# A change to a kernel

A Trainium2 kernel in raw Bass. Each change is traced through the code before it is run; then its result is given, and at the end why.

## The inputs

From the reference program:

~~~python
kernel_name = 'mk_perceiver_d2_seqx_r4_2e2080'
~~~

The reference program's inputs, by name, type and shape:

~~~text
x: float32 [1, 256, 512]
ctx_2048: float32 [1, 4096, 512]
L0_xattn_Wq: float32 [512, 512]
L0_xattn_Wk: float32 [512, 512]
L0_xattn_Wv: float32 [512, 512]
L0_attn_Wq: float32 [512, 512]
L0_attn_bq: float32 [512]
L0_attn_Bq: float32 [16, 512]
L0_attn_Aq: float32 [512, 16]
L0_attn_Wk: float32 [512, 512]
L0_attn_bk: float32 [512]
L0_attn_Bk: float32 [16, 512]
L0_attn_Ak: float32 [512, 16]
L0_attn_Wv: float32 [512, 512]
L0_attn_bv: float32 [512]
L0_attn_Bv: float32 [16, 512]
L0_attn_Av: float32 [512, 16]
L0_attn_Wo: float32 [512, 512]
L0_attn_bo: float32 [512]
L0_attn_Bo: float32 [16, 512]
L0_attn_Ao: float32 [512, 16]
L0_ffn_gate_w: float32 [16, 512]
L0_ffn_w_gate: float32 [16, 512, 352]
L0_ffn_w_up: float32 [16, 512, 352]
L0_ffn_w_down: float32 [16, 352, 512]
L0_ffn_ws_gate: float32 [512, 704]
L0_ffn_ws_up: float32 [512, 704]
L0_ffn_ws_down: float32 [704, 512]
L1_xattn_wq: float32 [512, 512]
L1_xattn_bq: float32 [512]
L1_xattn_wkv: float32 [1024, 512]
L1_xattn_bkv: float32 [1024]
L1_xattn_wp: float32 [512, 512]
L1_xattn_bp: float32 [512]
L1_attn_wq: float32 [512, 512]
L1_attn_wk: float32 [512, 128]
L1_attn_wv: float32 [512, 128]
L1_attn_wo: float32 [512, 512]
L1_ffn_wg: float32 [32, 512]
L1_ffn_w1: float32 [32, 512, 192]
L1_ffn_v1: float32 [32, 512, 192]
L1_ffn_w2: float32 [32, 192, 512]
~~~

## The kernel

This version passes the check below. Parts that the changes do not touch are left out, as marked.

~~~python
from contextlib import ExitStack
import concourse.bass as bass
import numpy as np
from concourse import mybir
F32 = mybir.dt.float32
F32R = mybir.dt.float32r
F16 = mybir.dt.float16
BF16 = mybir.dt.bfloat16
I32 = mybir.dt.int32
ALU = mybir.AluOpType
ACT = mybir.ActivationFunctionType
AX = mybir.AxisListType.X
P = 128
D = 512
NC = D // P
L = 256
NT = L // P
M = 4096
MT = M // P
LN_EPS = 1e-5
ROUND = 12582912.0
class Shared:
    pass
def stage_setup(nc, ctx, A):
    g = Shared()
    g.x = ctx.enter_context(nc.sbuf_tensor("x_res", [P, NT, D], F32))
    g.xn = ctx.enter_context(nc.sbuf_tensor("x_norm", [P, NT, D], F32))
    g.xnT = ctx.enter_context(nc.sbuf_tensor("x_norm_T", [P, NC, L], F32))
    g.ident = ctx.enter_context(nc.sbuf_tensor("ident", [P, P], F32))
    g.ident16 = ctx.enter_context(nc.sbuf_tensor("ident16", [P, P], F16))
    g.ones = ctx.enter_context(nc.sbuf_tensor("ones", [P, P], F32))
    g.zeros = ctx.enter_context(nc.sbuf_tensor("zeros", [P, 512], BF16))
# ... lines 33 to 39 stand in the diff
    cleared = ctx.enter_context(nc.semaphore("ident_cleared"))
    made = ctx.enter_context(nc.semaphore("ident_made"))
    with nc.semaphore("first_of_stages") as first:
        g.stage_semaphores = range(first.num, 256)
    with nc.Block() as block:
        @block.sync
        def _(sp):
            sp.dma_start(g.x[:, :, :], A["x"]).then_inc(loaded, 16)
            sp.wait_ge(loaded, 16)
        @block.gpsimd
        def _(pool):
# ... lines 51 to 55 left out
            pool.affine_select(out=g.ident[:, :], in_=g.ident[:, :], compare_op=ALU.not_equal, fill=1.0,
                               base=0, pattern=[[-1, P]], channel_multiplier=1).then_inc(made, 1)
# ... lines 58 to 71 stand in the diff
                if i:
                    sp.sem_clear(g.stage_semaphores)
                prefetch(sp)
            @block.vector
            def _(dve):
# ... lines 77 to 79 left out
                for t in range(NT):
                    dve.bn_aggr(mv[:, t, :], stats[:, t, :]).then_inc(g.step, 1)
                dve.wait_ge(g.step, 2 * NT * (i + 1))
                dve.tensor_scalar(veps[:, :], mv[:, :, 1], LN_EPS, None, ALU.add).then_inc(g.var_ready, 1)
                dve.wait_ge(g.rstd_ready, i + 1)
# ... lines 85 to 98 stand in the diff
                        last = pe.transpose(g.bank[c // 2][:, (c % 2) * L + t * P:(c % 2) * L + (t + 1) * P],
                                            g.xn[:, t, c * P:(c + 1) * P], g.ident[:, :])
                    if c % 2:
# ... lines 102 to 108 stand in the diff
    with nc.Block() as block:
        @block.sync
        def _(sp):
            sp.dma_start(out, g.x[:, :, :]).then_inc(stored, 16)
            sp.wait_ge(stored, 16)
XH = 32
XHD = D // XH
# ... lines 116 to 135 stand in the diff
    return pe.matmul(out, a[0], b[1], start=False, stop=stop, skip_group_check=True)
RSQRT_STEPS = 10
def rsqrt(dve, y, x, t, done, count):
    dve.tensor_scalar(y.bitcast(I32), x.bitcast(I32), -0.5, 1597463007.0, ALU.mult, ALU.add).then_inc(done, 1)
    for i in range(3):
# ... lines 141 to 143 left out
        dve.scalar_tensor_tensor(out=t, in0=t, scalar=-0.5, in1=x, op0=ALU.mult, op1=ALU.mult).then_inc(done, 1)
        dve.wait_ge(done, count + 3 * i + 3)
        dve.scalar_tensor_tensor(out=y, in0=t, scalar=1.5, in1=y, op0=ALU.add, op1=ALU.mult).then_inc(done, 1)
# ... lines 147 to 152 stand in the diff
            return ctx.enter_context(nc.sbuf_tensor("x0_" + name, shape, dt))
        def sem(name):
            return ctx.enter_context(nc.semaphore("x0_" + name))
        HH, HP, HG = XH // 2, XH // 4, XH // 8
        HW = HH * XHD
        STEPS = 2 * MT
        SLOTS = 4
        K_STEPS = RSQRT_STEPS + 2
        q_rows = sb("q_rows", [P, XP, L], F16)
        w_raw = sb("w_raw", [P, NC, 2 * D], F32)
        w_hi = sb("w_hi", [P, NC, 2 * D], F32R)
        w_lo = sb("w_lo", [P, NC, 2 * D], F32R)
        ctx_raw = sb("ctx_raw", [P, SLOTS, NC * P], F32)
        ctx_loaded = [sem(f"ctx_loaded{n}") for n in range(SLOTS)]
        wq = sb("wq", [P, NC, D], F32)
        wq_loaded = sem("wq_loaded")
# ... lines 169 to 188 left out
        ctx_hi = sb("ctx_hi", [P, SLOTS, NC * P], F32R)
        ctx_lo = sb("ctx_lo", [P, SLOTS, NC * P], F32R)
# ... lines 191 to 197 left out
        k_stack = sb("k_stack", [P, 2, HH, 4, XHD], F16)
# ... lines 199 to 205 stand in the diff
            sem(n) for n in ("q_projected", "q_squared", "q_step", "q_stacked", "q_turned", "q_placed",
                             "w_rounded", "w_split"))
        (ctx_hi_ready, ctx_split, consts_ready, k_projected, v_projected, k_squared, k_copied, k_step, k_scaled,
         k_stacked, vals_ready, scores_ready, probs_ready, pv_done, acc_taken) = (
             sem(n) for n in (
                 "ctx_hi_ready", "ctx_split", "consts_ready", "k_projected", "v_projected", "k_squared", "k_copied",
# ... lines 212 to 217 stand in the diff
        acc, s_bank, kv_bank, spare_bank = g.bank[0:2], g.bank[2:6], g.bank[6], g.bank[7]
        k_part, v_part = kv_bank[:, 0:HW], kv_bank[:, HW:2 * HW]
        def turns(eng, body, rounds=MT // SLOTS - 1):
# ... lines 221 to 230 left out
        with nc.Block() as block:
            @block.sync
            def _(sp):
# ... lines 234 to 246 left out
                for n in range(2):
# ... lines 248 to 256 stand in the diff
            @block.gpsimd
            def _(pool):
                pool.memset(vals[:, :, :, XHD:XHD + 1], 1.0).then_inc(consts_ready, 1)
# ... lines 260 to 402 left out
            def _(dve):
# ... lines 404 to 468 left out
                for b in (1, 3):
                    dve.wait_ge(q_turned, b + 1)
# ... lines 471 to 476 stand in the diff
                        split_ctx(n + 4, s)
                    if at == MT:
                        dve.wait_ge(pv_done, 4 * MT + HG)
                        dve.tensor_copy(oT[:, 2:4, :].rearrange("p a n -> p (a n)"), acc[1]).then_inc(acc_taken, 1)
                    if s % 2 == 0 and at + 3 < STEPS:
# ... lines 482 to 487 stand in the diff
                turns(dve, body, MT // SLOTS - 2)
        with nc.Block() as block:
            @block.scalar
            def _(act):
                for b in range(2):
                    act.activation(oT[:, 4 + 2 * b:6 + 2 * b, :].rearrange("p a n -> p (a n)"), acc[b],
                                   ACT.Copy).then_inc(oT_ready, 1)
# ... lines 495 to 520 left out
def attention_core(nc, g, tag, pairs, scale, q_of, k_of, pv_of, mask, outT):
    LAG, TAKE_LAG, S_BANKS, SLOTS = 4, 2, 4, 5
    items = pairs * NT
    with ExitStack() as ctx:
        def sb(name, shape, dt):
            return ctx.enter_context(nc.sbuf_tensor(tag + name, shape, dt))
        def sem(name):
            return ctx.enter_context(nc.semaphore(tag + name))
        masked = sb("masked", [P, SLOTS, 2, L], F32) if mask is not None else None
        probs = sb("probs", [P, SLOTS, 2, L], F32)
        probsT = sb("probsT", [P, 2, NT, 2, L], F32)
        peak = sb("peak", [P, items, 2], F32)
# ... lines 533 to 614 left out
            def _(pool):
                for i in range(items):
                    pool.wait_ge(inverse_ready, i + 1)
                    pool.tensor_scalar(probs[:, i % SLOTS, 0, :], probs[:, i % SLOTS, 0, :],
                                       inverse[:, i, 0:1], None, ALU.mult).then_inc(probs_a_ready, 1)
# ... lines 620 to 646 left out
def stage_attn0(nc, g, A):
    with ExitStack() as ctx:
        def sb(name, shape, dt):
            return ctx.enter_context(nc.sbuf_tensor("a0_" + name, shape, dt))
        def sem(name):
            return ctx.enter_context(nc.semaphore("a0_" + name))
# ... lines 653 to 657 left out
        qT = sb("qT", [P, NC, L], F32)
# ... lines 659 to 662 left out
# ... lines 663 to 673 stand in the diff
            def _(pool):
                pool.memset(low[:, :, :], 1.0).then_inc(low_cleared, 1)
                pool.memset(k_pad[:, :, :], 0.0).then_inc(pad_cleared, 1)
# ... lines 677 to 703 left out
            def _(dve):
# ... lines 705 to 712 left out
                for j in range(4):
# ... lines 714 to 719 stand in the diff
                for b in range(2):
                    act.activation(qT[:, 2 * b:2 * b + 2, :].rearrange("p c n -> p (c n)"), g.bank[4 + b][:, :],
                                   ACT.Copy)
# ... lines 723 to 752 left out
            def _(dve):
                dve.wait_ge(low2, 1)
                dve.tensor_scalar(low[0:RANK, 3, :], g.bank[0][0:RANK, 0:L], LORA, None,
                                  ALU.mult).then_inc(low2_made, 1)
                for t in range(NT):
                    dve.wait_ge(out_done, t + 1)
                    dve.tensor_tensor(g.x[:, t, :], g.x[:, t, :], g.bank[2 + t][:, :], ALU.add)
B_H, B_HD, B_KV = 32, 16, 8
def stage_attn1(nc, g, A):
    with ExitStack() as ctx:
        def sb(name, shape, dt):
            return ctx.enter_context(nc.sbuf_tensor("a1_" + name, shape, dt))
        def sem(name):
            return ctx.enter_context(nc.semaphore("a1_" + name))
        J, PAIRS, SEEN = B_H // B_KV, B_KV // 2, L + P
        keys_dram = nc.dram_tensor("a1_keys_dram", (B_KV * B_HD, L), F32, kind="Internal").ap()
        wq = sb("wq", [P, NC, D], F32)
# ... lines 770 to 780 left out
        peak = sb("peak", [P, NT, B_H], F32)
        peakT = sb("peakT", [B_H, L], F32)
        probs = sb("probs", [P, 2, J, SEEN], F32)
# ... lines 784 to 800 left out
        with nc.Block() as block:
# ... lines 802 to 958 left out
            def _(act):
# ... lines 960 to 965 left out
                for t in range(NT):
                    src = g.bank[t][:, 0:P].rearrange("p (n d) -> p n d", d=B_HD)
# ... lines 968 to 970 left out
                for n in range(B_KV):
# ... lines 972 to 974 left out
                    act.activation(probs[:, n % 2, :, :], g.psum[:, 0:4, 0:SEEN], ACT.Exp).then_inc(probs_ready, 1)
# ... lines 976 to 997 stand in the diff
    with ExitStack() as ctx:
        def sb(name, shape, dt, c=ctx):
            return c.enter_context(nc.sbuf_tensor("x1_" + name, shape, dt))
        def sem(name):
# ... lines 1002 to 1115 stand in the diff
                                 "scores_ready", "scores_read"))
            CHUNKS, UNITS, STEPS, BANKS = MT // 4, 4, 4, 4
# ... lines 1118 to 1121 left out
            def turns(eng, body):
# ... lines 1123 to 1127 left out
            with nc.Block() as block:
                @block.sync
                def _(sp):
                    def load(n, s):
                        sp.dma_start(ctx_raw[:, s, :, :], A["ctxT2"][n]).then_inc(ctx_loaded[s], 16)
                    def store(n, s, u):
                        sp.wait_ge(keys_hi_ready, n + 1)
                        sp.dma_start(keys_dram[n, 0], keys_hi[:, u, :, s * 2 * P:(s + 1) * 2 * P].bitcast(F32))\
                            .then_inc(hi_stored[s], 16)
                        sp.wait_ge(keys_lo_ready, n + 1)
# ... lines 1138 to 1156 stand in the diff
                    sp.wait_ge(stack_stored, 16 * 12)
# ... lines 1158 to 1172 left out
                def _(pe):
# ... lines 1174 to 1192 left out
                    def score(k, u, i, banks, read):
                        m, t = i // NT, i % NT
                        pe.wait_ge(scores_read, NC * NT * k + read + 1)
                        for j in range(BANKS):
                            rows = slice(32 * j, 32 * j + 32)
# ... lines 1198 to 1206 stand in the diff
                            if i < UNITS:
# ... lines 1208 to 1220 left out
                def _(act):
                    act.sem_inc(unit_taken, UNITS)
                    def take_keys(k, s, u, w, stored):
# ... lines 1224 to 1231 left out
                        if w:
# ... lines 1233 to 1235 left out
                            act.activation(keys_hi[:, u, :, s * 2 * P:(s + 1) * 2 * P], keys[:, s, :, :],
                                           ACT.Copy).then_inc(keys_hi_ready, 1)
                    def take_values(k, s, t):
# ... lines 1239 to 1247 stand in the diff
                                take_values(k, s, t)
# ... lines 1249 to 1254 left out
                def _(dve):
                    def split(n, s, loaded):
                        dve.wait_ge(ctx_loaded[s], loaded)
                        dve.tensor_copy(ctx_hi[:, s, :, :], ctx_raw[:, s, :, :]).then_inc(ctx_hi_ready, 1)
                        dve.wait_ge(ctx_hi_ready, n + 1)
                        dve.tensor_tensor(ctx_lo[:, s, :, :], ctx_raw[:, s, :, :], ctx_hi[:, s, :, :].bitcast(F32),
                                          ALU.subtract).then_inc(ctx_split, 1)
                    def body(k, u, prep):
                        for i in range(NC * NT):
                            m, t = i // NT, i % NT
# ... lines 1265 to 1282 stand in the diff
            return (h % 4) * NC + h // 4
        def load_keys(sp, n, s, cs=slice(0, NC), loaded=None):
            for rows, part in enumerate((0, 1, 0)):
                sp.dma_start(k_stack[Y_HD * rows:Y_HD * (rows + 1), s, :, :].bitcast(F32)
# ... lines 1287 to 1293 stand in the diff
                @block.vector
                def _(dve):
                    dve.tensor_reduce(peak[:, :, :], peaks[:, :, :, :], AX, ALU.max).then_inc(peak_found, 1)
                    dve.wait_ge(peak_turned, 1)
                    dve.tensor_scalar(peakT[:, :], g.bank[0][0:Y_H, 0:L], -1.0, None, ALU.mult).then_inc(peak_taken, 1)
# ... lines 1299 to 1308 left out
                def _(pool):
                    pool.memset(k_stack[3 * Y_HD:3 * Y_HD + 1, 0, :, :].bitcast(F32), 1.0)
                @block.scalar
                def _(act):
                    act.activation(k_stack[3 * Y_HD:3 * Y_HD + 1, 1, :, :].rearrange("p h (a n) -> p (h a) n", n=P),
                                   g.ones[3 * Y_HD:3 * Y_HD + 1, :].unsqueeze(1).to_broadcast([1, 2 * Y_H, P]),
                                   ACT.Copy)
                @block.sync
                def _(sp):
                    load_keys(sp, 0, 0, slice(0, NC // 2), k_first)
                    sp.wait_ge(peak_taken, 1)
                    sp.dma_start(q_stack[3 * Y_HD:3 * Y_HD + 1, :, :].bitcast(F32), peakT[:, :].bitcast(F32)).then_inc(peak_placed, 16)
                    load_keys(sp, 0, 0, slice(NC // 2, NC))
                    load_keys(sp, 1, 1)
# ... lines 1323 to 1329 stand in the diff
            ROWS = 3 * Y_HD + 1
            def turns(eng, body):
# ... lines 1332 to 1337 left out
            with nc.Block() as block:
                @block.sync
                def _(sp):
                    with sp.Fori(0, MT // 4 - 1) as i:
                        for s in range(2):
                            sp.wait_ge(s_ready, 16 * (2 * i + s) + 16)
                            load_keys(sp, 2 * i + s + 2, s)
# ... lines 1345 to 1380 left out
                def _(pe):
# ... lines 1382 to 1426 left out
                    for p in range(Y_PAIRS - LAG, Y_PAIRS):
                        values(MT - 1, 3, p)
                    pe.wait_ge(added, added_with(MT - 1, 3, Y_PAIRS - 2))
# ... lines 1430 to 1442 stand in the diff
             projected) = (sem("f_" + n) for n in (
                 "bv_loaded", "bp_loaded", "acc_taken", "turned", "inverted", "divided", "biased", "step",
                 "rounded", "o_turned", "o_taken", "projected"))
            with nc.Block() as block:
                @block.sync
                def _(sp):
                    sp.dma_start(bv[:, :], A["x1_bv"]).then_inc(bv_loaded, 16)
                    sp.dma_start(bp[:, :], A["x1_bp"]).then_inc(bp_loaded, 16)
# ... lines 1451 to 1485 left out
                def _(dve):
                    for t in range(NT):
# ... lines 1488 to 1493 left out
                        for j in (0, 2):
                            dve.tensor_tensor(o4[:, :, j:j + 2, :], v4[:, :, j:j + 2, :],
                                              inv[:, t, :, 2 - j:4 - j].unsqueeze(3).to_broadcast([P, 4, 2, Y_HD]),
                                              ALU.mult).then_inc(divided, 1)
                    dve.wait_ge(bv_loaded, 16)
                    for t in range(NT):
# ... lines 1500 to 1506 stand in the diff
                        dve.tensor_tensor(g.x[:, t, :], g.x[:, t, :], g.bank[6 + t][:, :], ALU.add)
def stage_moe(nc, g, A, tag, experts, best, hidden, shared, normalise):
# ... lines 1509 to 1517 left out
    with ExitStack() as ctx:
        def sb(name, shape, dt, c=ctx):
            return c.enter_context(nc.sbuf_tensor(tag + name, shape, dt))
        def sem(name):
            return ctx.enter_context(nc.semaphore(tag + name))
# ... lines 1523 to 1536 left out
        gate_loaded, logits_ready, shift_ready, exps_ready, step, x_rounded, x_split = (sem(n) for n in (
            "gate_loaded", "logits_ready", "shift_ready", "exps_ready", "step", "x_rounded", "x_split"))
# ... lines 1539 to 1574 left out
            def _(sp):
                with sp.Fori(0, total // 2 - 1) as i:
                    for u in range(2):
                        sp.wait_ge(gu_split, NC * (2 * i + u) + NC)
                        load_up(sp, 2 * i + u + 2, u)
                        sp.wait_ge(w_split, 2 * i + u + 1)
                        load_down(sp, 2 * i + u + 2, u)
# ... lines 1582 to 1761 left out
def stage_moe0(nc, g, A):
    stage_moe(nc, g, A, "m0_", 16, 2, 352, 2, False)
def stage_moe1(nc, g, A):
    tag, E, BEST, H = "m1_", 32, 8, 192
    PAIRS, FC, REST = E // 2, 3, H - P
    with ExitStack() as ctx:
        def sb(name, shape, dt):
            return ctx.enter_context(nc.sbuf_tensor(tag + name, shape, dt))
        def sem(name):
            return ctx.enter_context(nc.semaphore(tag + name))
# ... lines 1772 to 1830 left out
        with nc.Block() as block:
# ... lines 1832 to 1988 left out
            def _(pe):
# ... lines 1990 to 2023 left out
                def body(k, u, at):
                    if at + 1 < PAIRS:
                        for j in range(2):
# ... lines 2027 to 2039 stand in the diff
def lay_out(inputs):
# ... lines 2041 to 2047 left out
    kv = np.concatenate([a["L0_xattn_Wk"], a["L0_xattn_Wv"]], axis=0)
# ... lines 2049 to 2073 left out
        rest = wg.shape[2] % P
# ... lines 2075 to 2079 left out
        return np.stack(np.split(w, 2, axis=axis))
# ... lines 2081 to 2086 left out
    rest = np.stack([wu[:, :, P:], wg[:, :, P:]], axis=2)
# ... lines 2088 to 2098 left out
    A = {name[3:]: nc.dram_tensor(name, array.shape, mybir.dt.from_np(array.dtype), kind="ExternalInput").ap()
         for name, array in arrays.items()}
# ... lines 2101 to 2104 left out
~~~

## The check

Each version is built for the chip and then run in the instruction-level simulator with its race detector on. The run must end, and the outputs must be finite and agree with the reference within bounds. A version can fail by a data race, a semaphore race, a deadlock, NaN or inf, wrong values, a read of memory that it has not written, or a refusal by the build. The simulator fills memory that was never written with NaN and refuses most reads of bytes that still belong to an earlier tile.

## Change 1, to the kernel above

~~~diff
--- before.py
+++ after.py
@@ -33,7 +33,7 @@
     g.neg_half = ctx.enter_context(nc.sbuf_tensor("neg_half", [P, 64], F32))
     g.psum = ctx.enter_context(nc.psum_tensor("psum", [P, 8, 512], F32))
     g.bank = [g.psum[:, i, :] for i in range(8)]
-    g.norms = 0
+    g.norms = g.turns = 0
     g.step, g.var_ready, g.rstd_ready, g.normed, g.turned = (
         ctx.enter_context(nc.semaphore("norm_" + n)) for n in ("step", "var_ready", "rstd_ready", "normed", "turned"))
     loaded = ctx.enter_context(nc.semaphore("x_loaded"))
@@ -58,14 +58,15 @@
             pool.wait_ge(made, 1)
             pool.tensor_copy(g.ident16[:, :], g.ident[:, :])
     return g
-def stage_layernorm(nc, g, tag, prefetch):
+def stage_layernorm(nc, g, tag, prefetch, turn=True, beside_pe=None, beside_act=None):
     with ExitStack() as ctx:
         stats = ctx.enter_context(nc.sbuf_tensor(tag + "stats", [P, NT, 6], F32))
         mv = ctx.enter_context(nc.sbuf_tensor(tag + "mean_var", [P, NT, 2], F32))
         veps = ctx.enter_context(nc.sbuf_tensor(tag + "var_eps", [P, NT], F32))
         rstd = ctx.enter_context(nc.sbuf_tensor(tag + "rstd", [P, NT], F32))
-        i = g.norms
+        i, j = g.norms, g.turns
         g.norms += 1
+        g.turns += turn
         with nc.Block() as block:
             @block.sync
             def _(sp):
@@ -85,14 +86,19 @@
                 for t in range(NT):
                     dve.tensor_scalar(g.xn[:, t, :], g.x[:, t, :], mv[:, t, 0:1], rstd[:, t:t + 1],
                                       ALU.subtract, ALU.mult).then_inc(g.normed, 1)
-                dve.wait_ge(g.turned, 2 * i + 1)
-                dve.tensor_copy(g.xnT[:, 0:2, :].rearrange("p c n -> p (c n)"), g.bank[0][:, :])
+                if turn:
+                    dve.wait_ge(g.turned, 2 * j + 1)
+                    dve.tensor_copy(g.xnT[:, 0:2, :].rearrange("p c n -> p (c n)"), g.bank[0][:, :])
             @block.gpsimd
             def _(pool):
                 pool.wait_ge(g.var_ready, i + 1)
                 pool.tensor_tensor(rstd[:, :], veps[:, :], g.neg_half[:, 0:NT], ALU.pow).then_inc(g.rstd_ready, 1)
             @block.tensor
             def _(pe):
+                if beside_pe is not None:
+                    beside_pe(pe)
+                if not turn:
+                    return
                 pe.wait_ge(g.normed, NT * (i + 1))
                 for c in range(NC):
                     for t in range(NT):
@@ -102,7 +108,11 @@
                         last.then_inc(g.turned, 1)
             @block.scalar
             def _(act):
-                act.wait_ge(g.turned, 2 * i + 2)
+                if beside_act is not None:
+                    beside_act(act)
+                if not turn:
+                    return
+                act.wait_ge(g.turned, 2 * j + 2)
                 act.activation(g.xnT[:, 2:4, :].rearrange("p c n -> p (c n)"), g.bank[1][:, :], ACT.Copy)
 def stage_finish(nc, ctx, g, out):
     stored = ctx.enter_context(nc.semaphore("out_stored"))
@@ -116,20 +126,6 @@
 XP = XH // 2
 XG = XH // 4
 RMS_EPS = 1e-6
-class WeightSplit:
-    def __init__(self, nc, ctx, tag, src, raw, hi, lo):
-        self.src, self.raw, self.hi, self.lo = src, raw, hi, lo
-        self.loaded = [ctx.enter_context(nc.semaphore(f"{tag}loaded{c}")) for c in range(NC)]
-        self.rounded = ctx.enter_context(nc.semaphore(tag + "rounded"))
-    def load(self, sp):
-        for c in range(NC):
-            sp.dma_start(self.raw[:, c, :], self.src[:, c, :]).then_inc(self.loaded[c], 16)
-    def round(self, act, c):
-        act.wait_ge(self.loaded[c], 16)
-        act.activation(self.hi[:, c, :], self.raw[:, c, :], ACT.Copy).then_inc(self.rounded, 1)
-    def rest(self, eng, c):
-        eng.wait_ge(self.rounded, c + 1)
-        return eng.tensor_tensor(self.lo[:, c, :], self.raw[:, c, :], self.hi[:, c, :].bitcast(F32), ALU.subtract)
 def product3(pe, out, a, b, start, stop):
     pe.matmul(out, a[0], b[0], start=start, stop=False, skip_group_check=True)
     pe.matmul(out, a[1], b[0], start=False, stop=False, skip_group_check=True)
@@ -147,6 +143,14 @@
     dve.wait_ge(done, count + RSQRT_STEPS)
 def heads_of(a, d):
     return a.rearrange("p (h d) -> p h d", d=d)
+def early_weights(nc, ctx, g):
+    g.x1_wqp = ctx.enter_context(nc.sbuf_tensor("e_wqp", [P, 2 * NC, D], F32))
+    g.x1_wq, g.x1_wp = g.x1_wqp[:, :NC, :], g.x1_wqp[:, NC:, :]
+    g.x1_w = ctx.enter_context(nc.sbuf_tensor("e_w", [P, 2, NC, 2 * D], F32R))
+    g.x1_w_hi, g.x1_w_lo = g.x1_w[:, 0, :, :], g.x1_w[:, 1, :, :]
+def early_context(nc, ctx, g):
+    g.x1_ctx_hi = ctx.enter_context(nc.sbuf_tensor("e_ctx_hi", [P, 2, NC, 2 * P], F32R))
+    g.x1_ctx_lo = ctx.enter_context(nc.sbuf_tensor("e_ctx_lo", [P, 2, NC, 2 * P], F32R))
 def stage_cross0(nc, g, A):
     with ExitStack() as ctx:
         def sb(name, shape, dt):
@@ -199,7 +203,7 @@
         keysT = sb("keysT", [P, 2, HP, P], F16)
         vals = sb("vals", [P, 2, HH, XHD + 1], F32)
         probs = sb("probs", [P, HG, 4 * L], F32)
-        oT = sb("oT", [P, XG, L], F32)
+        oT = wq.rearrange("p a (b n) -> p (a b) n", n=L)
         rsum = sb("rsum", [P, NT, XH], F32)
         o = sb("o", [P, NT, D], F32)
         (q_projected, q_squared, q_step, q_stacked, q_turned, q_placed, w_rounded, w_split) = (
@@ -212,6 +216,11 @@
                  "k_step", "k_scaled", "k_stacked", "vals_ready", "scores_ready",
                  "probs_ready", "pv_done", "acc_taken"))
         turn_begun = sem("turn_begun")
+        e_grid = sb("e_grid", [P, 2, NC], F32)
+        e_per_grid = sb("e_per_grid", [P, 2, NC], F32)
+        early_loaded = [sem(f"early_loaded{n}") for n in range(2 * NC)]
+        early_grid = sem("early_grid")
+        EARLY_LOADS, EARLY_WORK = MT - 11, MT - 5
         keys_turned = [sem("keys_turned0"), sem("keys_turned1")]
         oT_ready, oT_turned, rsum_ready, o_ready = (sem(n) for n in ("oT_ready", "oT_turned", "rsum_ready",
                                                                     "o_ready"))
@@ -248,9 +257,15 @@
                     turn(n, n, n)
                 for n in range(2, SLOTS):
                     load_next(n, n, n)
+                def load_early(k):
+                    for n in (2 * k, 2 * k + 1):
+                        dst, src = ((g.x1_wq, "x1_wq"), (g.x1_wp, "x1_wp"))[n // NC]
+                        sp.dma_start(dst[:, n % NC, :], A[src][:, n % NC, :]).then_inc(early_loaded[n], 16)
                 def body(n, s, at):
                     if at + 2 * SLOTS < STEPS:
                         load_next(n + SLOTS, s, at)
+                    if EARLY_LOADS <= at < EARLY_LOADS + NC:
+                        load_early(at - EARLY_LOADS)
                     if at + 2 < STEPS:
                         turn(n + 2, (s + 2) % SLOTS, at + 2)
                 turns(sp, body, MT // SLOTS - 3)
@@ -471,6 +486,14 @@
                     dve.tensor_copy(q_rows[:, 4 * b:4 * b + 4, :].rearrange("p a n -> p (a n)"),
                                     (acc + s_bank[2:4])[b].bitcast(F16)).then_inc(q_placed, 1)
                 split_ctx(3, 3)
+                def early(k):
+                    i, step = k // 5, k % 5
+                    if step == 0:
+                        for m in range(NC):
+                            dve.wait_ge(early_loaded[NC * i + m], 16)
+                    w = (g.x1_wq, g.x1_wp)[i]
+                    grid_step(dve, step, [w[:, m, :] for m in range(NC)], e_grid[:, i, :], e_per_grid[:, i, :],
+                              early_grid, i * GRID_STEPS[-1] * NC)
                 def body(n, s, at):
                     if at + 4 < STEPS:
                         dve.wait_ge(v_projected, n + 1)
@@ -482,6 +505,8 @@
                         norm_two(n + 2)
                     if at + 2 < STEPS:
                         stack(n + 2, (s + 2) % SLOTS)
+                    if at % MT >= EARLY_WORK:
+                        early(at % MT - EARLY_WORK + 5 * (at // MT))
                     if at == 0:
                         for c in range(NC):
                             split_w(1, c)
@@ -663,11 +688,19 @@
         down_loaded, up_loaded, low_made, low_cleared, pad_cleared, q_done, k_done, v_done, lowo_made = (
             sem(n) for n in ("down_loaded", "up_loaded", "low_made", "low_cleared", "pad_cleared", "q_done",
                              "k_done", "v_done", "lowo_made"))
+        ctx_raw = sb("ctx_raw", [P, 2, NC, 2 * P], F32)
+        kv_raw = sb("kv_raw", [P, NC, 2 * D], F32)
+        ctx_loaded, ctx_rounded = [sem("ctx_loaded0"), sem("ctx_loaded1")], sem("ctx_rounded")
+        kv_loaded, kv_rounded = [sem(f"kv_loaded{c}") for c in range(NC)], sem("kv_rounded")
         def prefetch(sp):
             sp.dma_start(down[:, :, :, :], A["a0_down"]).then_inc(down_loaded, 16)
             sp.dma_start(up[:, :, :], A["a0_up"]).then_inc(up_loaded, 16)
             for n in (1, 0, 2, 3):
                 sp.dma_start(w[n][:, :, :], A["a0_w" + names[n] + "T"]).then_inc(w_loaded[n], 16)
+            for s in range(2):
+                sp.dma_start(ctx_raw[:, s, :, :], A["ctxT2"][s]).then_inc(ctx_loaded[s], 16)
+            for c in range(NC):
+                sp.dma_start(kv_raw[:, c, :], A["x1_wkvT"][:, c, :]).then_inc(kv_loaded[c], 16)
         stage_layernorm(nc, g, "ln_a0_", prefetch)
         with nc.Block() as block:
             @block.gpsimd
@@ -714,6 +747,18 @@
                     for b in range(2):
                         dve.tensor_copy(pad[32 * j:32 * j + 32, 2 * b:2 * b + 2, j, :],
                                         g.bank[6 + b][32 * j:32 * j + 32, :].rearrange("p (m n) -> p m n", m=2))
+                for s in range(2):
+                    dve.wait_ge(ctx_loaded[s], 16)
+                    dve.tensor_copy(g.x1_ctx_hi[:, s, :, :], ctx_raw[:, s, :, :]).then_inc(ctx_rounded, 1)
+                    dve.wait_ge(ctx_rounded, s + 1)
+                    dve.tensor_tensor(g.x1_ctx_lo[:, s, :, :], ctx_raw[:, s, :, :],
+                                      g.x1_ctx_hi[:, s, :, :].bitcast(F32), ALU.subtract)
+                for c in range(NC):
+                    dve.wait_ge(kv_loaded[c], 16)
+                    dve.tensor_copy(g.x1_w_hi[:, c, :], kv_raw[:, c, :]).then_inc(kv_rounded, 1)
+                    dve.wait_ge(kv_rounded, c + 1)
+                    dve.tensor_tensor(g.x1_w_lo[:, c, :], kv_raw[:, c, :], g.x1_w_hi[:, c, :].bitcast(F32),
+                                      ALU.subtract)
             @block.scalar
             def _(act):
                 act.wait_ge(q_done, 1)
@@ -976,22 +1021,33 @@
 Y_H, Y_HD = 16, 32
 Y_PAIRS = Y_H // 2
 QMAX = 127.0
-def round_to_grid(dve, tiles, grid, per_grid, done, count):
-    T = range(len(tiles))
+def grid_step(dve, step, tiles, grid, per_grid, done, count):
     def col(a, i):
         return a[:, i:i + 1]
-    for step, run in enumerate((
-            lambda i: dve.tensor_reduce(col(grid, i), tiles[i], AX, ALU.max, apply_absolute_value=True),
-            lambda i: dve.tensor_scalar(col(grid, i), col(grid, i), 1.0 / QMAX, 1e-8, ALU.mult, ALU.max),
-            lambda i: dve.reciprocal(col(per_grid, i), col(grid, i)),
-            lambda i: dve.tensor_scalar(tiles[i], tiles[i], col(per_grid, i), ROUND, ALU.mult, ALU.add),
-            lambda i: dve.tensor_scalar(tiles[i], tiles[i], ROUND + QMAX, ROUND - QMAX, ALU.min, ALU.max),
-            lambda i: dve.tensor_scalar(tiles[i], tiles[i], ROUND, col(grid, i), ALU.subtract, ALU.mult))):
+    T = range(len(tiles))
+    if step:
+        dve.wait_ge(done, count + GRID_STEPS[step - 1] * len(tiles))
+    if step == 0:
         for i in T:
-            if step:
-                dve.wait_ge(done, count + len(tiles) * (step - 1) + i + 1)
-            run(i).then_inc(done, 1)
-    count += 6 * len(tiles)
+            dve.tensor_reduce(col(grid, i), tiles[i], AX, ALU.max, apply_absolute_value=True).then_inc(done, 1)
+    elif step == 1:
+        dve.tensor_scalar(grid, grid, 1.0 / QMAX, 1e-8, ALU.mult, ALU.max).then_inc(done, len(tiles))
+        dve.wait_ge(done, count + 2 * len(tiles))
+        dve.reciprocal(per_grid, grid).then_inc(done, len(tiles))
+    elif step == 2:
+        for i in T:
+            dve.tensor_scalar(tiles[i], tiles[i], col(per_grid, i), ROUND, ALU.mult, ALU.add).then_inc(done, 1)
+    elif step == 3:
+        for i in T:
+            dve.tensor_scalar(tiles[i], tiles[i], ROUND + QMAX, ROUND - QMAX, ALU.min, ALU.max).then_inc(done, 1)
+    else:
+        for i in T:
+            dve.tensor_scalar(tiles[i], tiles[i], ROUND, col(grid, i), ALU.subtract, ALU.mult).then_inc(done, 1)
+GRID_STEPS = (1, 3, 4, 5, 6)
+def round_to_grid(dve, tiles, grid, per_grid, done, count):
+    for step in range(len(GRID_STEPS)):
+        grid_step(dve, step, tiles, grid, per_grid, done, count)
+    count += GRID_STEPS[-1] * len(tiles)
     dve.wait_ge(done, count)
     return count
 def stage_cross1(nc, g, A):
@@ -1002,114 +1058,49 @@
             return ctx.enter_context(nc.semaphore("x1_" + name))
         keys_dram = nc.dram_tensor("x1_keys_dram", (MT // 2, 2, P, NC, 2 * P), F32, kind="Internal").ap()
         wpT = sb("wpT", [P, NC, D], F32)
+        wqT = sb("wqT", [P, NC, D], F32)
         q_stack = sb("q_stack", [P, Y_H, L], F32R)
         bias = sb("bias", [P, 2, NC], F32)
         vals = sb("vals", [P, MT, D], F32)
         peaks = sb("peaks", [P, NT, Y_H, MT // 4], F32)
-        pass_scope = ExitStack()
-        qT_hi = sb("qT_hi", [P, NC, L], F32R, pass_scope)
-        qT_lo = sb("qT_lo", [P, NC, L], F32R, pass_scope)
-        stack_stored = sem("stack_stored")
-        ctx_raw = sb("ctx_raw", [P, 2, NC, 2 * P], F32, pass_scope)
+        w_turned, w_copied = sem("w_turned"), sem("w_copied")
+        bias_loaded = sem("bias_loaded")
         ctx_loaded = [sem("ctx_loaded0"), sem("ctx_loaded1")]
-        w_hi = sb("w_hi", [P, NC, 2 * D], F32R, pass_scope)
-        w_lo = sb("w_lo", [P, NC, 2 * D], F32R, pass_scope)
-        with ExitStack() as c1:
-            wq = sb("wq", [P, NC, D], F32, c1)
-            wp = sb("wp", [P, NC, D], F32, c1)
-            wqT = sb("wqT", [P, NC, D], F32, c1)
-            xqT = sb("xqT", [P, NC, L], F32, c1)
-            qT = sb("qT", [P, NC, L], F32, c1)
-            per_grid = sb("per_grid", [P, 16], F32, c1)
-            grid = sb("grid", [P, 16], F32, c1)
-            (wq_loaded, wp_loaded, bias_loaded, grid_step, x_rounded, wq_rounded,
-             wp_rounded, x_turned, w_turned, w_copied, x_copied, q_done, q_ready, split) = (sem(n) for n in (
-                 "wq_loaded", "wp_loaded", "bias_loaded", "grid_step",
-                 "x_rounded", "wq_rounded", "wp_rounded", "x_turned", "w_turned", "w_copied", "x_copied",
-                 "q_done", "q_ready", "split"))
-            kv_raw = vals[:, 0:2 * NC, :].rearrange("p (c h) d -> p c (h d)", h=2)
-            kv = WeightSplit(nc, ctx, "x1w_", A["x1_wkvT"], kv_raw, w_hi, w_lo)
+        with ExitStack() as c2:
+            ctx_raw = sb("ctx_raw", [P, 2, NC, 2 * P], F32, c2)
+            ctx_hi, ctx_lo, w_hi, w_lo = g.x1_ctx_hi, g.x1_ctx_lo, g.x1_w_hi, g.x1_w_lo
             def prefetch(sp):
-                sp.dma_start(wq[:, :, :], A["x1_wq"]).then_inc(wq_loaded, 16)
-                sp.dma_start(wp[:, :, :], A["x1_wp"]).then_inc(wp_loaded, 16)
                 sp.dma_start(bias[:, :, :], A["x1_bias"]).then_inc(bias_loaded, 16)
-                kv.load(sp)
                 for s in range(2):
-                    sp.dma_start(ctx_raw[:, s, :, :], A["ctxT2"][s]).then_inc(ctx_loaded[s], 16)
-            stage_layernorm(nc, g, "ln_x1_", prefetch)
-            with nc.Block() as block:
-                @block.gpsimd
-                def _(pool):
+                    sp.dma_start(ctx_raw[:, s, :, :], A["ctxT2"][2 + s]).then_inc(ctx_loaded[s], 16)
+            def turn_weights(pe):
+                for i, w in enumerate((g.x1_wq, g.x1_wp)):
                     for c in range(NC):
-                        kv.rest(pool, c)
-                @block.vector
-                def _(dve):
-                    n = round_to_grid(dve, [g.xn[:, t, :] for t in range(NT)], grid[:, 0:2], per_grid[:, 0:2],
-                                      grid_step, 0)
-                    dve.sem_inc(x_rounded, 1)
-                    dve.wait_ge(wq_loaded, 16)
-                    n = round_to_grid(dve, [wq[:, m, :] for m in range(NC)], grid[:, 2:6], per_grid[:, 2:6],
-                                      grid_step, n)
-                    dve.sem_inc(wq_rounded, 1)
-                    dve.wait_ge(wp_loaded, 16)
-                    n = round_to_grid(dve, [wp[:, m, :] for m in range(NC)], grid[:, 6:10], per_grid[:, 6:10],
-                                      grid_step, n)
-                    dve.sem_inc(wp_rounded, 1)
-                    dve.wait_ge(bias_loaded, 16)
-                    dve.wait_ge(q_done, 1)
-                    for m in range(NC):
-                        dve.tensor_scalar(qT[:, m, :], g.bank[2 + m // 2][:, (m % 2) * L:(m % 2 + 1) * L],
-                                          bias[:, 0, m:m + 1], Y_HD ** -0.5, ALU.add, ALU.mult).then_inc(q_ready, 1)
-                    dve.wait_ge(q_ready, NC)
-                    dve.tensor_copy(qT_hi[:, :, :], qT[:, :, :]).then_inc(split, 1)
-                    dve.wait_ge(split, 1)
-                    dve.tensor_tensor(qT_lo[:, :, :], qT[:, :, :], qT_hi[:, :, :].bitcast(F32),
-                                      ALU.subtract).then_inc(split, 1)
-                @block.tensor
-                def _(pe):
-                    pe.wait_ge(x_rounded, 1)
+                        if i:
+                            pe.wait_ge(w_copied, c + 1)
+                        for m in range(NC):
+                            last = pe.transpose(g.bank[4 + c][:, m * P:(m + 1) * P],
+                                                w[:, m, c * P:(c + 1) * P], g.ident[:, :])
+                        last.then_inc(w_turned, 1)
+            def copy_weights(act):
+                for i, dst in enumerate((wqT, wpT)):
                     for c in range(NC):
-                        for t in range(NT):
-                            last = pe.transpose(g.bank[c // 2][:, (c % 2) * L + t * P:(c % 2) * L + (t + 1) * P],
-                                                g.xn[:, t, c * P:(c + 1) * P], g.ident[:, :])
-                        if c % 2:
-                            last.then_inc(x_turned, 1)
-                    def turn(w, ready):
-                        pe.wait_ge(ready, 1)
-                        for c in range(NC):
-                            for m in range(NC):
-                                last = pe.transpose(g.bank[4 + c][:, m * P:(m + 1) * P],
-                                                    w[:, m, c * P:(c + 1) * P], g.ident[:, :])
-                            last.then_inc(w_turned, 1)
-                    turn(wq, wq_rounded)
-                    pe.wait_ge(w_copied, NC)
-                    pe.wait_ge(x_copied, 2)
-                    for m in range(NC):
-                        for c in range(NC):
-                            last = pe.matmul(g.bank[2 + m // 2][:, (m % 2) * L:(m % 2 + 1) * L],
-                                             wqT[:, c, m * P:(m + 1) * P], xqT[:, c, :], start=(c == 0),
-                                             stop=(c == NC - 1))
-                    last.then_inc(q_done, 1)
-                    turn(wp, wp_rounded)
-                @block.scalar
-                def _(act):
-                    for b in range(2):
-                        act.wait_ge(x_turned, b + 1)
-                        act.activation(xqT[:, 2 * b:2 * b + 2, :].rearrange("p c n -> p (c n)"), g.bank[b][:, :],
-                                       ACT.Copy).then_inc(x_copied, 1)
-                    for c in range(NC):
-                        kv.round(act, c)
-                    for i, dst in enumerate((wqT, wpT)):
-                        for c in range(NC):
-                            act.wait_ge(w_turned, NC * i + c + 1)
-                            act.activation(dst[:, c, :], g.bank[4 + c][:, :], ACT.Copy).then_inc(w_copied, 1)
-        with ExitStack() as c2:
-            ctx_hi = sb("ctx_hi", [P, 2, NC, 2 * P], F32R, c2)
-            ctx_lo = sb("ctx_lo", [P, 2, NC, 2 * P], F32R, c2)
-            keys = sb("keys", [P, 2, NC, 2 * P], F32, c2)
+                        act.wait_ge(w_turned, NC * i + c + 1)
+                        act.activation(dst[:, c, :], g.bank[4 + c][:, :], ACT.Copy).then_inc(w_copied, 1)
+            stage_layernorm(nc, g, "ln_x1_", prefetch, False, turn_weights, copy_weights)
+            xqT = g.x1_wq[:, 0:2, :].rearrange("p a (b n) -> p (a b) n", n=L)
+            qT = g.x1_wq[:, 2:4, :].rearrange("p a (b n) -> p (a b) n", n=L)
+            keys = g.x1_wp.rearrange("p (s a) (b n) -> p s (a b) n", s=2, n=2 * P)
+            qT_hi = sb("qT_hi", [P, NC, L], F32R, c2)
+            qT_lo = sb("qT_lo", [P, NC, L], F32R, c2)
             keys_hi = sb("keys_hi", [P, 2, NC, 4 * P], F32R, c2)
+            per_grid = sb("per_grid", [P, NT], F32, c2)
+            grid = sb("grid", [P, NT], F32, c2)
+            stack_stored = sem("stack_stored")
             hi_stored = [sem("hi_stored0"), sem("hi_stored1")]
             lo_stored = [sem("lo_stored0"), sem("lo_stored1")]
+            grid_done, x_rounded, x_turned, x_copied, q_done, q_ready, q_split = (sem(n) for n in (
+                "grid_done", "x_rounded", "x_turned", "x_copied", "q_done", "q_ready", "q_split"))
             keys_lo_ready = sem("keys_lo_ready")
             ctx_hi_ready, ctx_split, unit_done, unit_taken, keys_hi_ready, scores_ready, scores_read = (
                 sem(n) for n in ("ctx_hi_ready", "ctx_split", "unit_done", "unit_taken", "keys_hi_ready",
@@ -1138,19 +1129,21 @@
                         sp.dma_start(keys_dram[n, 1], keys[:, s, :, :]).then_inc(lo_stored[s], 16)
                     def turn(i, u):
                         for s in range(2):
-                            sp.wait_ge(ctx_split, 2 * i + s + 1)
-                            load(2 * i + s + 2, s)
                             store(2 * i + s, s, u)
+                        for s in range(2):
+                            sp.wait_ge(ctx_split, 2 * i + s + 3)
+                            load(2 * i + s + 4, s)
+                    sp.wait_ge(q_split, 2)
                     for rows, src in enumerate((qT_hi, qT_hi, qT_lo)):
                         for j in range(4):
                             sp.dma_start(q_stack[32 * rows:32 * rows + 32, j::4, :].bitcast(F32),
                                          src[32 * j:32 * j + 32, :, :].bitcast(F32)).then_inc(stack_stored, 16)
-                    turn(0, 0)
                     with sp.Fori(0, CHUNKS // 2 - 1) as i:
+                        turn(2 * i, 0)
                         turn(2 * i + 1, 1)
-                        turn(2 * i + 2, 0)
-                    for s in range(2):
-                        store(2 * CHUNKS - 2 + s, s, 1)
+                    for k in (CHUNKS - 2, CHUNKS - 1):
+                        for s in range(2):
+                            store(2 * k + s, s, k % 2)
                     for s in range(2):
                         sp.wait_ge(hi_stored[s], 16 * CHUNKS)
                         sp.wait_ge(lo_stored[s], 16 * CHUNKS)
@@ -1198,9 +1191,27 @@
                             last = pe.matmul(banks[j], qT_hi[rows, m, t * P:(t + 1) * P], keys_hi[rows, u, m, :],
                                              start=True, stop=True)
                         last.then_inc(scores_ready, 1)
+                    def query():
+                        pe.wait_ge(x_rounded, 1)
+                        for c in range(NC):
+                            for t in range(NT):
+                                last = pe.transpose(g.bank[c // 2][:, (c % 2) * L + t * P:(c % 2) * L + (t + 1) * P],
+                                                    g.xn[:, t, c * P:(c + 1) * P], g.ident[:, :])
+                            if c % 2:
+                                last.then_inc(x_turned, 1)
+                        pe.wait_ge(x_copied, 2)
+                        for m in range(NC):
+                            for c in range(NC):
+                                last = pe.matmul(g.bank[2 + m // 2][:, (m % 2) * L:(m % 2 + 1) * L],
+                                                 wqT[:, c, m * P:(m + 1) * P], xqT[:, c, :], start=(c == 0),
+                                                 stop=(c == NC - 1))
+                        last.then_inc(q_done, 1)
                     for s in range(2):
                         for w in range(2):
                             keys_of(0, s, w)
+                        if s == 0:
+                            query()
+                    pe.wait_ge(q_split, 1)
                     def body(k, u, prep):
                         for i in range(NC * NT):
                             s, w = i // 2 % 2, i % 2
@@ -1239,9 +1250,14 @@
                         act.wait_ge(unit_done, value_unit(k, s, t) + 1)
                         act.activation(vals[:, bass.ds(4 * k + 2 * s + t, 1), :].rearrange("p a n -> p (a n)"),
                                        g.bank[4 + (2 * s + t) % 4][:, :], ACT.Copy).then_inc(unit_taken, 1)
+                    act.wait_ge(bias_loaded, 16)
                     for s in range(2):
                         for w in range(2):
                             take_keys(0, s, 0, w, None)
+                        if s == 0:
+                            act.wait_ge(x_turned, 1)
+                            act.activation(xqT[:, 0:2, :].rearrange("p c n -> p (c n)"), g.bank[0][:, :],
+                                           ACT.Copy).then_inc(x_copied, 1)
                     def body(k, u, prep):
                         for s in range(2):
                             for t in range(2):
@@ -1265,18 +1281,34 @@
                             if prep and i in (2, 4):
                                 s = i // 4
                                 dve.wait_ge(unit_done, value_unit(k, s, 1) + 1)
-                                split(2 * k + 2 + s, s, 16 * (k + 2))
+                                split(2 * k + 2 + s, s, 16 * (k + 1))
                             dve.wait_ge(scores_ready, NC * NT * k + i + 1)
                             at = 0 if prep or i <= UNITS else BANKS * (i % 2)
                             dve.tensor_reduce(peaks[:, t, 4 * m:4 * m + 4, bass.ds(k, 1)].rearrange("p h k -> p (h k)"),
                                               g.psum[:, at:at + BANKS, :], AX, ALU.max).then_inc(scores_read, 1)
+                    def query():
+                        round_to_grid(dve, [g.xn[:, t, :] for t in range(NT)], grid[:, :], per_grid[:, :], grid_done, 0)
+                        dve.sem_inc(x_rounded, 1)
+                        dve.wait_ge(x_turned, 2)
+                        dve.tensor_copy(xqT[:, 2:4, :].rearrange("p c n -> p (c n)"), g.bank[1][:, :])\
+                            .then_inc(x_copied, 1)
+                        dve.wait_ge(bias_loaded, 16)
+                        dve.wait_ge(q_done, 1)
+                        for m in range(NC):
+                            dve.tensor_scalar(qT[:, m, :], g.bank[2 + m // 2][:, (m % 2) * L:(m % 2 + 1) * L],
+                                              bias[:, 0, m:m + 1], Y_HD ** -0.5, ALU.add, ALU.mult).then_inc(q_ready, 1)
+                        dve.wait_ge(q_ready, NC)
+                        dve.tensor_copy(qT_hi[:, :, :], qT).then_inc(q_split, 1)
+                        dve.wait_ge(q_split, 1)
+                        dve.tensor_tensor(qT_lo[:, :, :], qT, qT_hi[:, :, :].bitcast(F32),
+                                          ALU.subtract).then_inc(q_split, 1)
                     dve.sem_inc(scores_read, 1)
-                    split(0, 0, 16)
-                    split(1, 1, 16)
+                    dve.sem_inc(ctx_hi_ready, 2)
+                    dve.sem_inc(ctx_split, 2)
+                    query()
                     turns(dve, body)
-        pass_scope.close()
-        k_stack = sb("k_stack", [P, 2, Y_H, 2 * P], F32R)
-        sums = sb("sums", [P, Y_PAIRS, 2 * L], F32)
+        k_stack = g.x1_w.rearrange("p s c (a n) -> p s (c a) n", n=2 * P)
+        sums = g.x1_wqp
         k_loaded = [sem("k_loaded0"), sem("k_loaded1")]
         k_first = sem("k_first")
         def k_place(h):
@@ -1287,7 +1319,9 @@
                              .rearrange("d (j c) n -> d j c n", j=4)[:, :, cs, :],
                              keys_dram[n, part].rearrange("(j d) c n -> d j c n", j=4)[:, :, cs, :])\
                     .then_inc(k_loaded[s] if loaded is None else loaded, 16)
-        with nc.sbuf_tensor("x1_peak", [P, NT, Y_H], F32) as peak, nc.sbuf_tensor("x1_peakT", [Y_H, L], F32R) as peakT:
+        with ExitStack() as c3:
+            peak = sb("peak", [P, NT, Y_H], F32, c3)
+            peakT = sb("peakT", [Y_H, L], F32, c3)
             peak_found, peak_turned, peak_taken, peak_placed = (
                 sem(n) for n in ("peak_found", "peak_turned", "peak_taken", "peak_placed"))
             with nc.Block() as block:
@@ -1323,7 +1357,7 @@
                     sp.wait_ge(peak_placed, 16)
         with ExitStack() as c4:
             RING, LAG, BANKS = Y_PAIRS, 4, 4
-            probs = sb("probs", [P, RING, 2 * L], F32, c4)
+            probs = sb("probs", [P, Y_PAIRS, 2 * L], F32, c4)
             warm = sb("warm", [P, 1], F32, c4)
             s_ready, probs_ready, pv_done, added = (
                 sem(n) for n in ("s_ready", "probs_ready", "pv_done", "added"))
@@ -1430,13 +1464,10 @@
                     for p in range(Y_PAIRS):
                         add_up(p, sums)
         with ExitStack() as c5:
-            oT = sb("oT", [P, 4, L], F32, c5)
-            sT = sb("sT", [P, 4, L], F32, c5)
+            oT, sT, o, oqT = (vals[:, 2 * i:2 * i + 2, :] for i in range(4))
+            oT, sT, oqT = (v.rearrange("p a (b n) -> p (a b) n", n=L) for v in (oT, sT, oqT))
             inv = sb("inv", [P, NT, 4, 4], F32, c5)
-            o = sb("o", [P, NT, D], F32, c5)
-            oqT = sb("oqT", [P, NC, L], F32, c5)
-            bv = sb("bv", [P, D], F32, c5)
-            bp = sb("bp", [1, D], F32, c5)
+            bv, bp = wqT[:, 0, :], wqT[0:1, 1, :]
             per_grid = sb("per_grid2", [P, NT], F32, c5)
             grid = sb("grid2", [P, NT], F32, c5)
             (bv_loaded, bp_loaded, acc_taken, turned, inverted, divided, biased, step, rounded, o_turned, o_taken,
@@ -1500,7 +1531,7 @@
                         dve.wait_ge(divided, 2 * t + 2)
                         dve.tensor_tensor(o[:, t, :], o[:, t, :], bv[:, :], ALU.add).then_inc(biased, 1)
                     dve.wait_ge(biased, NT)
-                    round_to_grid(dve, [o[:, t, :] for t in range(NT)], grid, per_grid, step, 0)
+                    round_to_grid(dve, [o[:, t, :] for t in range(NT)], grid[:, :], per_grid[:, :], step, 0)
                     dve.sem_inc(rounded, 1)
                     for t in range(NT):
                         dve.wait_ge(projected, t + 1)
@@ -2027,13 +2058,18 @@
                             up(k + 1, 1 - u, j)
                     down(k, u)
                 turns(pe, body)
-STAGES = {"x0": stage_cross0, "a0": stage_attn0, "m0": stage_moe0,
-          "x1": stage_cross1, "a1": stage_attn1, "m1": stage_moe1}
-def perceiver(nc, A, out, stages=tuple(STAGES)):
+def perceiver(nc, A, out):
     with ExitStack() as ctx:
         g = stage_setup(nc, ctx, A)
-        for name in stages:
-            STAGES[name](nc, g, A)
+        with ExitStack() as until_x1:
+            early_weights(nc, until_x1, g)
+            stage_cross0(nc, g, A)
+            early_context(nc, until_x1, g)
+            stage_attn0(nc, g, A)
+            stage_moe0(nc, g, A)
+            stage_cross1(nc, g, A)
+        stage_attn1(nc, g, A)
+        stage_moe1(nc, g, A)
         stage_finish(nc, ctx, g, out)
 def chunked(w):
     return np.ascontiguousarray(w.reshape(-1, P, w.shape[-1]).transpose(1, 0, 2))
~~~

### Trace

1. Hunks in order.
 - Setup: `g.turns` counter added.
 - `stage_layernorm`: `turn`, `beside_pe`, `beside_act`; waits on `g.turned` use `j`.
 - `WeightSplit` removed.
 - `early_weights`, `early_context`: `e_wqp`, `e_w`, `e_ctx_hi`, `e_ctx_lo`.
 - cross0: `oT` becomes a view of `wq`; `early_loaded`, `early_grid`; SP loads and DVE rounding of wq and wp.
 - attn0: `ctx_raw`, `kv_raw` loads, split on DVE.
 - `grid_step` replaces the body of `round_to_grid`.
 - cross1: weights turned beside the layernorm through banks 4 to 7 with `w_turned`, `w_copied`; `query()` on PE and DVE; context pipeline shifted by two; `k_stack`, `sums`, `keys`, `xqT`, `qT` become views.
 - Peak scope: `peakT` becomes F32. Last part: `oT`, `sT`, `o`, `oqT`, `bv`, `bp` become views.
 - `perceiver`: scope `until_x1`.

2. Norm counters. With `turn=False` only in cross1, earlier norms have i = j. The norm after cross1 has j = i - 1, so PE's two increments make 2j + 2, and the waits are 2j + 1 and 2j + 2. `g.normed` still counts NT per norm, because DVE writes `g.xn` in either case. These counts agree.

3. `grid_step` with four tiles, count 0. Step 0 adds 4. Step 1 waits for 4, adds 4, waits for 8, adds 4, giving 12. Step 2 waits for GRID_STEPS[1]*4 = 12 and adds 4, giving 16. Step 3 waits for 16, giving 20. Step 4 waits for 20, giving 24. For i = 1 the count starts at 6*4 = 24. Is an increment of 4 legal on a compute instruction? The Trainium skill's overview says compute semaphores increment by 1, but shows no refusal of a larger amount by the build. This leaves a small risk of refusal.

4. Early loads in cross0. SP issues at at = 21 to 24, two slices each, n = 0 to 7. DVE begins at at = 27 and waits for `early_loaded[0..3]` at 16, each semaphore belonging to one DMA. The second half begins at at = 59 with k = 5 and waits for slices 4 to 7. Do static tests hold inside the runtime loops? The round arguments 5 and 6 leave 20 and 24 steps looped, and 21 and 27 lie outside; the body of `turns` is left out, so this is only consistent. The view `oT`: [P, 4, 512] split by 256 gives [P, 8, 256], which is XG = 8. `oT` is written after `pv_done` waits late in the stage, behind PE's query matmuls in issue order.

5. attn0 split: `ctx_rounded` s + 1 and `kv_rounded` c + 1 each follow DVE's own copy, and the raw slices have one load semaphore each. `ctx_hi` is read in cross1 only after block ends. Closed.

6. Space in cross1, bytes per partition. Setup: 3*4096 + 512 + 256 + 512 + 1024 + 256 = 14848. `until_x1`: 16384 + 32768 + 8192 + 8192 = 65536. Stage: 8192 + 8192 + 16384 + 32 + 65536 + 1024 = 99360. `c2`: 8192 + 4096 + 4096 + 16384 + 8 + 8 = 32784. Sum 212528, against 224 - 16, about 208 KiB or about 212,800. It leaves about 300 bytes; rounding the small tensors to 32 bytes adds 48. The norm's own tiles are allocated before most of `c2` and freed. It fits on these numbers. Cross0 and moe0 cannot be totalled from the printed lines.

7. Context pipeline in cross1. `ctx_split` starts at 2 by `dve.sem_inc(ctx_split, 2)`. Chunks 2 and 3 come from the prefetch, and `split(2k+2+s, s, 16*(k+1))` at k = 0 waits for 16. SP waits for `ctx_split` 2i + s + 3 = 3, then loads chunk 4. The last turn, i = 5, loads 14 and 15, and CHUNKS = 8 gives 16 chunks. Stores for k = 6 and 7 follow. This balances.

8. `query`: `x_copied` gets one from ACT and one from DVE, and PE waits for 2, so both are needed. `xqT` overwrites `g.x1_wq` slices 0 and 1 only in a later block than PE's weight transposes. `qT` uses slices 2 and 3. `keys` uses `x1_wp`, also turned by then. These aliases hold if blocks end in a barrier.

9. Now the block of the cross1 layernorm. Its SP program is `if i: sp.sem_clear(g.stage_semaphores)` followed by `prefetch(sp)`. The range is `range(first.num, 256)`, taken during setup, so it covers every semaphore that a stage allocates. In cross1 `w_turned, w_copied = sem("w_turned"), sem("w_copied")` are such stage semaphores, and i is above 0.

10. Are these used in the same block? PE runs `beside_pe(pe)` first: four transposes, then `last.then_inc(w_turned, 1)`. ACT runs `act.wait_ge(w_turned, NC * i + c + 1)`, then a copy with `.then_inc(w_copied, 1)`. PE later waits `pe.wait_ge(w_copied, c + 1)`. Before the change every increment and wait of PE, ACT, DVE and Pool in this block was on the `norm_` semaphores, which are allocated in setup before `first_of_stages`; stage semaphores in this block were touched only by SP's prefetch, after its own clear.

11. Does any line order the clear before PE's increment or ACT's wait? `turn_weights` begins with transposes of data written in cross0, with no wait for i = 0. `copy_weights` begins with the wait on `w_turned` itself. SP increments nothing after the clear that either waits for. The prefetch increments `bias_loaded`, but neither helper waits for it. The engines have independent instruction streams, joined only by semaphores, as the architecture page of the Trainium skill states. The barrier at the end of the previous block puts the clear after earlier stages, yet leaves it unordered with its neighbours in this block.

12. Consequence: a late clear could erase `w_turned` = 1, after which ACT could never see 8. In likely timing SP clears at once and PE's first increment comes later, so values would probably be right, but the order is not established.

13. The remaining hunks: `peakT` in F32 is DMA-copied into `q_stack` by bitcast, and the shift is shared by numerator and sum. The final views each occupy two slices of `vals`, 0 to 7, after attention has ended; `bv` and `bp` sit in `wqT`, whose last reader is `query`.

14. Ranking: the unordered `sem_clear` against `w_turned` and `w_copied` exists on every schedule and is reached at cross1's layernorm. The increment of 4 and unprinted space totals are weaker, earlier risks. The expected result is a semaphore race report.

Verdict before the run: it fails with a semaphore race (chance of passing: 14 in 100).

### Result

The version failed with a semaphore race.

~~~text
SemaphoreRace: PE (I-5098) increments semaphore 219:x1_w_turned from 0 to 1 but is not ordered after SP (I-5073), which cleared it: on hardware the increment may land before that and be discarded.
~~~

## Trying a fix

Steps 9 to 11 found it: SP's clear (I-5073) and PE's increment of 219:x1_w_turned from 0 to 1 (I-5098) share a block unordered. x1_w_copied has the same slip. Both need allocation before "first_of_stages", outside the cleared range; they serve one stage, so no clear is needed.

~~~diff
--- before.py
+++ after.py
@@ -38,4 +38,5 @@
         ctx.enter_context(nc.semaphore("norm_" + n)) for n in ("step", "var_ready", "rstd_ready", "normed", "turned"))
     loaded = ctx.enter_context(nc.semaphore("x_loaded"))
+    g.w_turned, g.w_copied = (ctx.enter_context(nc.semaphore("beside_" + n)) for n in ("w_turned", "w_copied"))
     cleared = ctx.enter_context(nc.semaphore("ident_cleared"))
     made = ctx.enter_context(nc.semaphore("ident_made"))
@@ -1064,5 +1065,5 @@
         vals = sb("vals", [P, MT, D], F32)
         peaks = sb("peaks", [P, NT, Y_H, MT // 4], F32)
-        w_turned, w_copied = sem("w_turned"), sem("w_copied")
+        w_turned, w_copied = g.w_turned, g.w_copied
         bias_loaded = sem("bias_loaded")
         ctx_loaded = [sem("ctx_loaded0"), sem("ctx_loaded1")]
~~~

The cleared range no longer holds either semaphore; like the norm_ ones they start at zero, and both end at 8 with no later use. Every stage now has two fewer semaphores, and the printed counts suggest room. No SBUF is added. The main risk is a second fault in the rebuilt cross1 pipeline or the final views, which the first report stopped short of. Chance of passing: 77 in 100.

The patched version passed the check.

The run confirms that moving `w_turned` and `w_copied` ahead of `first_of_stages` is enough for the check; the patched version was not run on a chip. The patch cures the fault and adds no wait, so PE and ACT still work beside the layernorm. It gives up two semaphores in the cleared range for the whole kernel. That "the printed counts suggest room" leaned on left-out allocations. No other printed stage passes a helper into the layernorm block.

## Why change 1 failed

The rule is the message's: an increment that the clear must not discard has to be ordered after the clear. Before the change PE and ACT used only `norm_` semaphores in this block, all outside the cleared range.

On a chip a late clear would discard a count: at most 7 remain, and ACT waits for 8 for ever (not run). Likely timing puts the clear first, but nothing guarantees it.

The trace in hindsight. The forecast was right. Steps 9 to 11 decided it. One detail is false: step 4 puts the writes of `oT` late in the stage, but DVE's copy into `oT[:, 2:4, :]` stands at `at == MT`, halfway through the `2 * MT` steps; it still follows a wait on `pv_done`. Recounted: the cross1 space total of 212528 bytes leaves about 300 under about 212,800, the last looped `turn` loads chunks 14 and 15, and ACT's last wait is for 8. The patched version keeps the increment of 4 in `grid_step`, the views and the buffers, so step 3's doubt about a build refusal and the space doubt of steps 6 and 14 are settled for this check. Step 4 rested partly on the left-out body of `turns`.

To carry over. When work is added to a block whose SP program clears a range of semaphores, check that each semaphore the added work increments or waits on lies outside that range, or that the work stands in SP's own program after its clear, or that a wait or a barrier orders that work after the clear.
